# A change to a kernel

A Trainium2 kernel in raw Bass. Each change is traced through the code before it is run; then its result is given, and at the end why.

## The inputs

The reference program's inputs, by name, type and shape:

~~~text
L0_attn_x: float32 [2, 1024, 512]
L0_attn_Wq: float32 [16, 32, 32]
L0_attn_Wdkv: float32 [16, 128, 32]
L0_attn_Wuk: float32 [16, 128, 32]
L0_attn_Wuv: float32 [16, 128, 32]
L0_attn_ln_g: float32 [16, 128]
L0_attn_ln_b: float32 [16, 128]
L0_attn_Wo_h: float32 [16, 32, 32]
L0_attn_Wo: float32 [512, 512]
L0_attn_bo: float32 [512]
L0_ffn_w_gate: float32 [512, 8]
L0_ffn_wi_0: float32 [8, 512, 256]
L0_ffn_wi_1: float32 [8, 512, 256]
L0_ffn_wo: float32 [8, 256, 512]
L0_c: float32 [2, 512]
L0_wmod: float32 [512, 3072]
L1_attn_Wqkv: float32 [512, 1536]
L1_attn_bqkv: float32 [1536]
L1_attn_Wo: float32 [512, 512]
L1_attn_bo: float32 [512]
L1_ffn_W1: float32 [2048, 512]
L1_ffn_W2: float32 [512, 2048]
L1_ffn_W3: float32 [2048, 512]
L1_c: float32 [2, 512]
L1_wmod: float32 [512, 3072]
~~~

## The kernel

This version passes the check below. Parts that the changes do not touch are left out, as marked.

~~~python
from contextlib import ExitStack
import concourse.bass as bass
import numpy as np
from concourse import mybir
P = 128
B, S, D = 2, 1024, 512
TOK = B * S
NT = TOK // P
KC = D // P
H, HD, LAT = 16, 32, 128
HG = P // HD
QB = S // P
QC = 512
NH = S // QC
E, M = 8, 256
F = 2048
FC = F // P
# ... lines 18 to 28 left out
RUN = P // FC
# ... lines 30 to 33 left out
def constant_table():
# ... lines 35 to 39 left out
    while had.shape[0] < P:
        if had.shape[0] == FC:
# ... lines 42 to 58 left out
class Modulation:
    SLOTS = 8
    def __init__(self, t, sem):
# ... lines 62 to 64 left out
        self.rows = [t.at(f"mod_rows{layer}", [P, 6, D], F32, (32, 144)[layer]) for layer in range(2)]
# ... lines 66 to 74 left out
        self.s_ev, self.s_tr, self.s_chain, self.s_out = (
# ... lines 76 to 83 left out
def modulation(nc, t, m, psum, layer, prefetch=None):
    wide, sel = m.wide, m.sel
    cT, sT, t1, t2, masks, ring, s_w, rows, pick = m.cT, m.sT, m.t1, m.t2, m.masks, m.ring, m.s_w, m.rows[layer], m.pick
    s_const, s_c, s_silu, s_pick, s_ps = m.s_const, m.s_c, m.s_silu, m.s_pick, m.s_ps
    s_ev, s_tr, s_out = m.s_ev[layer], m.s_tr[layer], m.s_out[layer]
# ... lines 89 to 91 left out
    with nc.Block() as block:
        if layer == 0:
            @block.sync
            def _(sp):
                sp.dma_start(t.const[:, :], t.d_const[:, 0:C_NEG]).then_inc(s_const, 16)
                sp.dma_start(masks[:, :], t.d_const[:, C_NEG:C_TRI]).then_inc(s_const, 16)
                for l in range(2):
                    for b in range(B):
                        src = t.d_c[l][b, :].rearrange("(k p) -> p k", p=P)
                        sp.dma_start(cT[:, l, :, b], src, allow_slow_non_contiguous=True).then_inc(s_c, 16)
                m.load(nc, sp, t, 0)
                prefetch(sp)
                m.load(nc, sp, t, 1)
            @block.scalar
            def _(act):
                act.wait_ge(s_c, 64)
                nc.scalar.activation(sT[:, :], cT[:, :, :, :].rearrange("p l k b -> p (l k b)"),
                                     ACT.Silu).then_inc(s_silu, 1)
        @block.vector
        def _(dve):
# ... lines 112 to 128 left out
            for s in range(6):
                dve.wait_ge(s_ps, 6 * layer + s + 1)
                nc.vector.tensor_copy(rows[:, s, :], psum[s % 2][:, :]).then_inc(s_ev, 1)
# ... lines 132 to 146 left out
        def _(pe):
            if layer == 0:
                pe.wait_ge(s_pick, 1)
            for s in range(6):
                n = 6 * layer + s
                pe.wait_ge(s_w[n % SLOTS], 16 * (n // SLOTS + 1))
                if s >= 2:
                    pe.wait_ge(s_ev, s - 1)
                for k in range(KC):
                    mm = nc.tensor.matmul(psum[s % 2][HD * k:HD * (k + 1), :], wide[:, layer * KC + k, :],
                                          ring[n % SLOTS][:, k, :], start=True, stop=True)
                mm.then_inc(s_ps, 1)
            for n in range(2 * B):
                s = GATES[n // B]
                pe.wait_ge(s_ev, s + 1)
                nc.tensor.matmul(SPREAD[n][:, :], pick[:, n % B, :], rows[:, s, :],
                                 start=True, stop=True).then_inc(s_tr, 1)
            for i, s in enumerate(COLS):
                for j in range(KC):
                    at = (i * KC + j) * B
                    mm = nc.tensor.matmul(TURNED[:, at:at + B], rows[:, s, j * P:(j + 1) * P], pick[:, :, 0],
                                          start=True, stop=True)
            mm.then_inc(s_tr, 1)
# ... lines 170 to 185 left out
def latent_weights(nc, t, lat, sem, psum):
# ... lines 187 to 198 left out
    with nc.Block() as block:
        @block.tensor
        def _(pe):
            pe.wait_ge(s_w, 16 * 7)
            nc.tensor.matmul(psum[0][:, :], t.avg[:, :], W["dkv"][:, :], start=True, stop=True).then_inc(s_pe, 1)
            pe.wait_ge(s_dve, 1)
            for g in range(KC):
                c = slice(g * P, (g + 1) * P)
                nc.tensor.matmul(psum[1][:, c], wc[:, c], wc[:, c], start=True, stop=True)
                for i, (n, m) in enumerate(pairs):
                    nc.tensor.matmul(psum[2 + i][:, c], W[n][:, c], wg[:, c], start=True, stop=True)
                    nc.tensor.transpose(psum[4 + i][:, c], nat[m][:, c], t.ident)
                    mm = nc.tensor.matmul(psum[6][:, (i * KC + g) * HG:(i * KC + g + 1) * HG], W[n][:, c],
                                          lnb[:, g * HG:(g + 1) * HG], start=True, stop=True)
            mm.then_inc(s_pe, 1)
            pe.wait_ge(s_dve, 2)
            for i, (n, m) in enumerate(pairs):
                for g in range(KC):
                    c = slice(g * P, (g + 1) * P)
                    nc.tensor.matmul(psum[2 + i][:, c], mt[n][:, c], bdt[m][:, c], start=True, stop=True)
                    mm = nc.tensor.matmul(psum[7][:, i * KC + g:i * KC + g + 1], bdt[m][:, c],
                                          col[n][:, g:g + 1], start=True, stop=True)
            mm.then_inc(s_pe, 1)
        @block.vector
        def _(dve):
# ... lines 224 to 241 left out
            for i, (n, m) in enumerate(pairs):
                nc.vector.tensor_tensor(blk4(mt[n][:, :]), blk4(psum[2 + i][:, :]), blk, ALU.mult)
                nc.vector.tensor_copy(bdt[m][:, :], psum[4 + i][:, :])
                part = psum[6][:, i * KC * HG:(i + 1) * KC * HG].rearrange("p (g a) -> p g a", a=HG)
                link(nc.vector.tensor_tensor(own[:, :, :], part,
# ... lines 247 to 249 left out
            nc.vector.memset(own[:, 0, 0:1], 0.0).then_inc(s_dve, 1)
            dve.wait_ge(s_pe, 3)
            scale = float(LAT) ** -0.5
            link(nc.vector.tensor_scalar(t.bd_k[:, :], psum[2][:, :], scale, None, ALU.mult))
            link(nc.vector.tensor_copy(t.bd_v[:, :], psum[3][:, :]))
            link(nc.vector.tensor_scalar(t.kb[:, :], psum[7][:, 0:KC], scale, None, ALU.mult))
            link(nc.vector.tensor_copy(t.vb[:, :], psum[7][:, KC:2 * KC]))
def layer_norm(nc, ctx, t, sem, psum, x, h, layer, half, name, loaded=None, save=None, tmp=128, prefetch=None, stats_done=False, saved=None, prepare=None, mixer=None):
    xn = [t.at(f"{name}_xn{i}", [P, 4, D], F32, tmp + 8 * i) for i in range(2)]
    stats = t.stats
    mv = t.at(f"{name}_mv", [P, NT, 2], F32, tmp + 17)
    std = t.at(f"{name}_std", [P, NT], F32, tmp + 18)
    s_chain, s_var, s_std, s_xn, s_tr, s_ev, s_sv = (
        sem(f"{name}_{n}") for n in ("chain", "var", "std", "xn", "tr", "ev", "sv"))
    GR = NT // 4
    with nc.Block() as block:
        @block.sync
        def _(sp):
            if prefetch is not None:
# ... lines 269 to 279 stand in the diff
            if loaded is not None:
                dve.wait_ge(loaded, 16 * GR)
            if not stats_done:
                for i in range(NT):
                    ins = nc.vector.bn_stats(stats[:, i, :], x[:, i, :])
                link(ins)
            for i in range(NT):
                ins = nc.vector.bn_aggr(mv[:, i, :], stats[:, i, :])
            link(ins)
            nc.vector.tensor_scalar(std[:, :], mv[:, :, 1], EPS, None, ALU.add).then_inc(s_var, 1)
            dve.wait_ge(s_std, 1)
            link(nc.vector.reciprocal(std[:, :], std[:, :]))
            for g in range(GR):
                if g >= 2:
                    dve.wait_ge(s_tr, g - 1)
                for i in range(4):
                    n = 4 * g + i
                    ins = nc.vector.tensor_scalar(xn[g % 2][:, i, :], x[:, n, :], mv[:, n, 0:1], std[:, n:n + 1],
                                                  ALU.subtract, ALU.mult)
                ins.then_inc(s_xn, 1)
            if prepare is not None:
                prepare.low(nc.vector, 0)
# ... lines 302 to 313 stand in the diff
                    for i in range(4):
# ... lines 315 to 324 stand in the diff
            nc.scalar.activation(std[:, :], std[:, :], ACT.Sqrt).then_inc(s_std, 1)
# ... lines 326 to 333 stand in the diff
                for k in range(KC):
                    at = k * B + b
                    dst = h[:, b, k, (g % NH) * QC:(g % NH + 1) * QC] if half == 0 else h[:, g, k, :]
# ... lines 337 to 345 stand in the diff
    turned = [t.at(f"lat_turned{i}", [P, QC], F32, 140 + 2 * i) for i in range(2)]
    tmp = [t.at(f"lat_tmp{i}", [P, QC], F32, 144 + 2 * i) for i in range(2)]
    rt = t.at("lat_rt", [P, B * KC, QB, HG], F32, 148)
    s_y, s_prod, s_vt, s_rt, s_rtd, s_wide, s_turn, s_rb, s_kraw, s_mul, s_add, s_v, s_vev = (
        sem(f"lkv_{n}") for n in ("y", "prod", "vt", "rt", "rtd", "wide", "turn", "rb", "kraw", "mul", "add", "v",
                                  "vev"))
    N = B * KC * NH
    SUB = QC // P
    VT, PY = psum[0], psum[4:8]
    PT, PK, PV = psum[1:3], psum[3:5], psum[5:8]
    def place(n):
        i, c = divmod(n, NH)
        b, g = divmod(i, KC)
        return i, c, b, g
    with nc.Block() as block:
        @block.tensor
        def _(pe):
            def variance(n):
                i, c, _, _ = place(n)
# ... lines 365 to 443 left out
        def _(act):
            act.wait_ge(s_rt, 1)
            nc.scalar.activation(rt[:, :, :, :], rt[:, :, :, :], ACT.Sqrt).then_inc(s_rtd, 1)
            for n in range(N):
                act.wait_ge(s_turn, n + 1)
                if n >= 2:
                    act.wait_ge(s_mul, n - 1)
                nc.scalar.activation(turned[n % 2][:, :], PT[n % 2][:, :], ACT.Copy).then_inc(s_rb, 1)
                i, c, _, g = place(n)
                act.wait_ge(s_mul, n + 1)
                nc.scalar.activation(k_all[:, i, c * QC:(c + 1) * QC], tmp[n % 2][:, :], ACT.Identity,
                                     bias=t.kb[:, g:g + 1]).then_inc(s_add, 1)
class QkvLoads:
# ... lines 457 to 460 left out
    def load(self, sp, t):
        for part in range(3):
            sp.dma_start(self.w[:, part, :, :],
                         t.d_Wqkv.rearrange("(k p) n -> p k n", p=P)[:, :, part * D:(part + 1) * D]
                         ).then_inc(self.s_w, 16)
        sp.dma_start(self.bias[:, :], t.d_bqkv.rearrange("(c p) -> p c", p=P),
                     allow_slow_non_contiguous=True).then_inc(self.s_w, 16)
def project_qkv(nc, t, ld, sem, psum, h, q_all, k_all, v_all, mixer):
    w, bias, s_w = ld.w, ld.bias, ld.s_w
    w_lo = t.at("qkv_wlo", [P, 3, KC, D], FR, 128)
    w_hi = t.at("qkv_whi", [P, 3, KC, D], FR, 152)
    h_lo = t.at("qkv_hlo", [P, B, KC, S], FR, 32)
    under_q = t.at("qkv_hhi", [P, B, KC, S], FR, 0)
    s_whi, s_wlo, s_hhi, s_hlo, s_ps, s_ev, s_vb = (
        sem(f"qkv_{n}") for n in ("whi", "wlo", "hhi", "hlo", "ps", "ev", "vb"))
    GR = B * NH
    OUTS = 2 * KC + QC // P
    parts = [(i % 2, i // 2) for i in range(2 * KC)]
    def here(x, T):
        return x[:, T // NH, :, (T % NH) * QC:(T % NH + 1) * QC]
# ... lines 481 to 488 stand in the diff
                for o in range(OUTS):
                    n = T * OUTS + o
                    if T == 0 and o in (0, 1, 2 * KC):
# ... lines 492 to 497 stand in the diff
                                part, g = parts[o]
                                left, right = a[:, part, k, g * P:(g + 1) * P], z[:, k, :]
                            else:
                                at = (o - 2 * KC) * P
                                left, right = z[:, k, at:at + P], a[:, 2, k, :]
                            mm = nc.tensor.matmul(psum[n % 8][:, :], left, right,
                                                  start=(k == 0 and r == 0), stop=(k == KC - 1 and r == 2))
                    mm.then_inc(s_ps, 1)
        @block.scalar
        def _(act):
            act.wait_ge(s_w, 64)
            for T in range(GR):
                if T == GR - 1:
                    act.wait_ge(s_ps, OUTS)
                elif T:
                    act.wait_ge(s_ps, (T - 1) * OUTS + 1)
                nc.scalar.activation(high(T), here(h, T), ACT.Copy).then_inc(s_hhi, 1)
                if T == 0:
                    for part in range(3):
                        nc.scalar.activation(w_hi[:, part, :, :], w[:, part, :, :], ACT.Copy).then_inc(s_whi, 1)
        @block.vector
        def _(dve):
            def low(T):
                dve.wait_ge(s_hhi, T + 1)
                nc.vector.tensor_tensor(here(h_lo, T), here(h, T), high(T).bitcast(F32),
                                        ALU.subtract).then_inc(s_hlo, 1)
            def low_weights(part):
                dve.wait_ge(s_whi, part + 1)
# ... lines 526 to 533 stand in the diff
                b, c = divmod(T, NH)
                for o in range(OUTS):
                    n = T * OUTS + o
                    dve.wait_ge(s_ps, n + 1)
                    if o < 2 * KC:
                        part, g = parts[o]
                        nc.vector.tensor_scalar((q_all, k_all)[part][:, b * KC + g, c * QC:(c + 1) * QC],
                                                psum[n % 8][:, :], bias[:, part * KC + g:part * KC + g + 1],
                                                scale if part == 0 else 1.0, ALU.add, ALU.mult).then_inc(s_ev, 1)
                    else:
                        if n == 2 * KC:
                            dve.wait_ge(mixer.s_st, 16 * FC)
                        nc.vector.tensor_copy(v_all[:, b * KC:(b + 1) * KC, c * 4 + o - 2 * KC, :],
                                              psum[n % 8][:, :].rearrange("p (g c) -> p g c", g=KC)
                                              ).then_inc(s_ev, 1)
                    if o == 2 and T + 1 < GR:
                        low(T + 1)
HP = 2
STEPS = [(c, tb) for c in range(NH) for tb in range(4 * c + 4)]
# ... lines 553 to 578 left out
def attention(nc, ctx, t, sem, psum, q_all, k_all, v_all, stack_at, name, o_lo, o_hi, ld):
# ... lines 580 to 598 left out
    PIECE = QC // CUT
    ORDER = ring_order(2 * NI - 1)
    PLACE = {what: j for j, what in enumerate(ORDER)}
    def bank(n, what):
# ... lines 603 to 605 left out
    with nc.Block() as block:
        @block.sync
        def _(sp):
            def stack(i, p):
                sp.wait_ge(s_split, i * 6 + 6)
                for r, (x, y) in enumerate(((qh, kh), (qh, kl), (ql, kh))):
                    for part, to in ((x, qs[p]), (y, ks[p])):
                        for a in range(HP):
                            src = part[64 * p + HD * a:64 * p + HD * a + HD, :].bitcast(F32)
# ... lines 615 to 638 left out
        def _(pool):
# ... lines 640 to 645 left out
            def low(i, x, hi, lo, c):
                pool.wait_ge(s_split, i * 6 + 2)
                held()
                part = slice(c * QC, (c + 1) * QC)
                nc.gpsimd.tensor_tensor(lo[:, part], x[:, i, part], hi[:, part].bitcast(F32),
# ... lines 651 to 659 left out
            def low_part(i, c):
                pool.wait_ge(s_ohi, i * NH + c + 1)
                part = slice(c * QC, (c + 1) * QC)
                nc.gpsimd.tensor_tensor(o_lo[:, i, part], q_all[:, i, part], o_hi[:, i, part].bitcast(F32),
# ... lines 664 to 708 left out
        def _(pe):
# ... lines 710 to 717 left out
            def score1(n, u):
# ... lines 719 to 722 left out
                nc.tensor.matmul(bank(n, u)[:, 0:cols], qs[n % 2][0:3 * HD, a, q * P:(q + 1) * P],
                                 ks[n % 2][0:3 * HD, a, c * QC:c * QC + cols], start=True, stop=True).then_inc(s_s1, 1)
            def turn(n, hf):
                pe.wait_ge(s_nm, 2 * n + hf + 1)
                bank_free(n, f"turn{hf}")
                for q in range(4):
                    mm = nc.tensor.transpose(bank(n, f"turn{hf}")[:, q * P:(q + 1) * P],
# ... lines 730 to 755 left out
            def item(i, p, prev, nxt):
                n = 2 * i + p
                for h in range(PAIRS):
# ... lines 759 to 767 left out
                    if nxt is not None and AHEAD[h] and not AHEAD[h - 1]:
# ... lines 769 to 773 left out
                    if nxt is not None and h == TURN_NEXT:
                        turn(n + 1, 0)
                    for s in (2 * h - LAG, 2 * h + 1 - LAG):
                        if s >= 0:
                            pv(i, p, s)
                        elif prev is not None:
# ... lines 780 to 795 left out
        def _(act):
            def rows(i, p, hf):
                act.wait_ge(s_mt, item_base(i, p, 2) + hf + 1)
                for a in range(HP):
                    ins = nc.scalar.activation(qs[p][3 * HD:P, a, hf * QC:(hf + 1) * QC],
                                               bank(2 * i + p, f"turn{hf}")[64 + HD * a:64 + HD * a + HD, :], ACT.Copy)
                ins.then_inc(s_row, 1)
            def store(i, p, c):
                act.wait_ge(s_pv, item_base(i, p, NSTEP) + (4, 12)[c])
                if c == 0 and not (isinstance(i, int) and i == 0):
                    act.wait_ge(s_res[p], i * 64)
                nc.scalar.activation(res[p][:, c * QC:(c + 1) * QC], POD[c][:, :], ACT.Copy).then_inc(s_od, 1)
            def high_part(i, c):
                act.wait_ge(s_div, (i * NH + c + 1) * CUT)
                part = slice(c * QC, (c + 1) * QC)
                nc.scalar.activation(o_hi[:, i, part], q_all[:, i, part], ACT.Copy).then_inc(s_ohi, 1)
            def item(i, p, prev, nxt):
                for s, (c, tb) in enumerate(STEPS):
# ... lines 814 to 818 left out
                    if s >= PTS or prev is not None:
# ... lines 820 to 825 left out
                    if s == 1 and prev is not None:
                        store(*prev, 1)
                    if s == 2 * TURN_OWN + 1:
                        rows(i, p, 1)
                    if s == 3 + LAG:
                        store(i, p, 0)
                    if nxt is not None and s == 2 * TURN_NEXT + 1:
                        rows(*nxt, 0)
            for x, hi in ((q_all, qh), (k_all, kh)):
                nc.scalar.activation(hi[:, :], x[:, 0, :], ACT.Copy).then_inc(s_split, 1)
            rows(0, 0, 0)
# ... lines 837 to 843 left out
            store(NI - 1, 1, 1)
# ... lines 845 to 849 left out
        def _(dve):
            def maxima(i, p, u0, u1):
                units = S1_UNITS[0] + S1_UNITS[1]
                for u in range(u0, u1):
# ... lines 854 to 856 left out
                    here = bank(2 * i + p, u)[:, 0:n]
# ... lines 858 to 882 left out
            def share(i, c):
                for p in range(2):
                    dve.wait_ge(s_res[p], (i + 1) * 64)
                for u in range(CUT):
                    part = slice(c * QC + u * PIECE, c * QC + (u + 1) * PIECE)
                    nc.vector.reciprocal(k_all[:, i, part], k_all[:, i, part]).then_inc(s_inv, 1)
                for u in range(CUT):
                    part = slice(c * QC + u * PIECE, c * QC + (u + 1) * PIECE)
                    dve.wait_ge(s_inv, (i * NH + c) * CUT + u + 1)
                    nc.vector.tensor_tensor(q_all[:, i, part], q_all[:, i, part], k_all[:, i, part],
                                            ALU.mult).then_inc(s_div, 1)
            dve.wait_ge(s_split, 2)
            for x, hi, lo in ((q_all, qh, ql), (k_all, kh, kl)):
                for c in range(2):
                    part = slice(c * QC, (c + 1) * QC)
                    nc.vector.tensor_tensor(lo[:, part], x[:, 0, part], hi[:, part].bitcast(F32),
# ... lines 899 to 903 left out
            def body(i, last):
                for it, nxt in (((i, 0), (i, 1)), ((i, 1), None if last else (i + 1, 0))):
# ... lines 906 to 910 left out
                    if nxt is not None:
# ... lines 912 to 921 left out
            part = slice(QC, 2 * QC)
            nc.vector.tensor_tensor(o_lo[:, NI - 1, part], q_all[:, NI - 1, part], o_hi[:, NI - 1, part].bitcast(F32),
                                    ALU.subtract).then_inc(s_olo, 1)
class ProjectionLoads:
# ... lines 926 to 937 left out
    def high(self, act):
        act.wait_ge(self.s_w, 16)
        act.activation(self.wo_hi[:, :, :], self.wo[:, :, :], ACT.Copy).then_inc(self.s_whi, 1)
# ... lines 941 to 944 left out
def output_projection(nc, ctx, t, sem, psum, o_lo, o_hi, ld, layer, name, prefetch=None, late=None, late_load=None):
# ... lines 946 to 953 left out
    with nc.Block() as block:
        @block.sync
        def _(sp):
            sp.dma_start(bo[:, :], ld.d_bo.rearrange("(o n) -> o n", o=1).broadcast_to([P, D])).then_inc(s_b, 16)
            if prefetch is not None:
                prefetch(sp)
            if late is not None:
                late_load(sp)
                sp.wait_ge(s_ps, NT)
                late.load(sp, late.LATE)
        @block.tensor
        def _(pe):
            for n in range(NT):
                b, q = divmod(n, QB)
                if n >= 4:
                    pe.wait_ge(s_sum, n - 3)
                for k in range(KC):
                    for r, (o, w) in enumerate(((o_hi, wo_hi), (o_hi, wo_lo), (o_lo, wo_hi))):
                        mm = nc.tensor.matmul(psum[n % 4][:, :], o[:, b * KC + k, q * P:(q + 1) * P], w[:, k, :],
                                              start=(k == 0 and r == 0), stop=(k == KC - 1 and r == 2))
                mm.then_inc(s_ps, 1)
                if n == 0:
                    pe.wait_ge(s_vbb, 2)
                    for k in range(KC):
                        for r, (v, w) in enumerate(((vbb_hi, wo_hi), (vbb_hi, wo_lo), (vbb_lo, wo_hi))):
                            mm = nc.tensor.matmul(psum[4][:, :], v[:, k, :], w[:, k, :],
                                                  start=(k == 0 and r == 0), stop=(k == KC - 1 and r == 2))
                    mm.then_inc(s_bp, 1)
        @block.vector
        def _(dve):
            wide = t.vb[:, :].unsqueeze(2).broadcast_to([P, KC, P])
            nc.vector.tensor_copy(vbb_hi[:, :, :], wide).then_inc(s_vbb, 1)
            dve.wait_ge(s_vbb, 1)
            nc.vector.tensor_tensor(vbb_lo[:, :, :], wide, vbb_hi[:, :, :].bitcast(F32), ALU.subtract).then_inc(s_vbb, 1)
            dve.wait_ge(s_bp, 1)
            dve.wait_ge(s_b, 16)
            nc.vector.tensor_tensor(shift[:, :], psum[4][:, :], bo[:, :], ALU.add).then_inc(s_shift, 1)
            dve.wait_ge(s_shift, 1)
            for n in range(NT):
                dve.wait_ge(s_ps, n + 1)
                if n >= TMPS:
                    dve.wait_ge(s_add, n - TMPS + 1)
                nc.vector.tensor_tensor(tmp[n % TMPS][:, :], psum[n % 4][:, :], shift[:, :], ALU.add).then_inc(s_sum, 1)
                dve.wait_ge(s_sum, n + 1)
                nc.vector.tensor_tensor(tmp[n % TMPS][:, :], tmp[n % TMPS][:, :], t.gate[:, layer, 0, n // QB, :],
                                        ALU.mult).then_inc(s_tmp, 1)
                if n >= 3:
                    dve.wait_ge(s_add, n - 2)
                    nc.vector.bn_stats(t.stats[:, n - 3, :], x[:, n - 3, :]).then_inc(s_stats, 1)
            dve.wait_ge(s_add, NT)
            for n in range(NT - 3, NT):
                nc.vector.bn_stats(t.stats[:, n, :], x[:, n, :]).then_inc(s_stats, 1)
        @block.gpsimd
        def _(pool):
            for n in range(NT):
                if n % 4 == 0:
                    pool.wait_ge(s_x[n // 4], 16)
                pool.wait_ge(s_tmp, n + 1)
                nc.gpsimd.tensor_tensor(x[:, n, :], x[:, n, :], tmp[n % TMPS][:, :], ALU.add).then_inc(s_add, 1)
class SparseExperts:
# ... lines 1014 to 1026 left out
        self.s_saved, self.s_early, self.s_whi, self.s_wlo = (
            sem(f"moe_{n}") for n in ("saved", "early", "whi", "wlo"))
        self.s_wi = [sem(f"moe_wi{i}") for i in range(E)]
        self.d_const = t.d_const
    def load(self, sp, experts):
        for e in experts:
            sp.dma_start(self.raw[e][:, :], self.d_wi[e].rearrange("p k w m -> p (k w m)")).then_inc(self.s_wi[e], 16)
    def high(self, act, group):
        for e in self.GROUPS[group]:
            act.wait_ge(self.s_wi[e], 16)
            if e in self.EARLY:
                act.wait_ge(self.s_saved, 16)
            act.activation(self.hi[:, e, :], self.raw[e][:, :], ACT.Copy).then_inc(self.s_whi, 1)
    def low(self, dve, group):
        for e in self.GROUPS[group]:
            dve.wait_ge(self.s_whi, self.ORDER.index(e) + 1)
            dve.tensor_tensor(self.lo[:, e, :], self.raw[e][:, :], self.hi[:, e, :].bitcast(F32),
                              ALU.subtract).then_inc(self.s_wlo, 1)
    def early(self, sp):
# ... lines 1046 to 1052 stand in the diff
        self.d_w2, self.d_turned, self.d_const = d_w2, d_turned, t.d_const
        self.s_across, self.s_done, self.s_ev, self.s_st, *self.s_in = t.s_mix
    def load(self, sp):
# ... lines 1056 to 1072 stand in the diff
                     self.rows[:, u, :]).then_inc(self.s_st, 16)
def sparse_experts(nc, t, sem, psum, moe, h, x, d_res, mixer):
    W, R = moe.WORK, moe.ROUTE
    tri = moe.const[:, 0:P]
    upto = moe.const[:, C_LE - C_TRI:C_LE - C_TRI + E * E].rearrange("p (a b) -> p a b", a=E)
    steps = moe.const[:, C_STEP - C_TRI:C_STEP - C_TRI + P]
    NP = 2 * NT
    tokens = moe.const[:, C_TOK - C_TRI:C_TOK - C_TRI + NP]
    beyond = moe.const[:, C_TOK - C_TRI + NP:C_TOK - C_TRI + NP + TILES]
    CH = 8
    stage = [t.at(f"moe_stage{i}", [P, D], F32, 160 + 2 * i) for i in range(3)]
    logit_rows = t.at("rt_rows", [P, QC], F32, R + 6)
    lg = t.at("rt_logits", [P, NT, E], F32, R)
    cmp_ = t.at("rt_cmp", [P, NT, E], F32, R + 0.5)
    rank = t.at("rt_rank", [P, NT, E], F32, R + 1)
    picks = t.at("rt_picks", [P, 2, NT, E], F32, R + 1.5)
    both = t.at("rt_both", [P, NT, E], F32, R + 2.5)
    place = t.at("rt_place", [P, NT, E], F32, R + 3)
    picked = t.at("rt_picked", [P, 2, NT, E], F32, R + 8)
# ... lines 1092 to 1096 left out
    which = t.at("rt_which", [P, TILES], F32, R + 1)
# ... lines 1098 to 1132 left out
    with nc.Block() as block:
        @block.sync
        def _(sp):
# ... lines 1136 to 1159 left out
            mixer.load(sp)
        @block.tensor
        def _(pe):
# ... lines 1163 to 1234 left out
                mm.then_inc(s_down, 1)
            pe.wait_ge(s_exp, 1)
            pe.wait_ge(moe.s_wlo, E)
            turn(0)
            turn(1)
            for j in range(TILES + 2):
                if j < TILES:
                    up(j)
                if 1 <= j <= TILES:
                    turn_hidden(j - 1)
                if j + 2 < TILES:
                    turn(j + 2)
                if j >= 2:
                    down(j - 2)
            for n in range(NT):
                pe.wait_ge(s_got[n // 4], 32)
                if n >= 4:
                    pe.wait_ge(s_new, n - 3)
# ... lines 1253 to 1258 stand in the diff
            act.wait_ge(s_logit, 1)
            nc.scalar.activation(logit_rows[:, :], psum[0][:, :], ACT.Copy).then_inc(s_lrow, 1)
            moe.high(nc.scalar, 2)
            for n in range(NT):
                act.wait_ge(s_turn, n + 1)
                if n >= 3:
                    act.wait_ge(s_kept[n % 3], 16 * (n // 3))
                nc.scalar.activation(stage[n % 3][:, :], TURN[n % 4][:, :], ACT.Copy).then_inc(s_row, 1)
            act.wait_ge(s_d, 1)
            nc.scalar.activation(ex, m2, ACT.Exp).then_inc(s_e, 1)
            moe.high(nc.scalar, 3)
            def x_high(j):
                act.wait_ge(s_xt, j + 1)
                if j >= 2:
                    act.wait_ge(s_up, j - 1)
                nc.scalar.activation(xt_hi[j % 2][:, :, :].rearrange("p k q -> p (k q)"), XT[j % 2][:, :],
                                     ACT.Copy).then_inc(s_xhi, 1)
            def down_high(j):
                act.wait_ge(s_wo[j % 3], 16 * (j // 3 + 1))
                nc.scalar.activation(wo_hi[j % 3][:, :, :].rearrange("p c d -> p (c d)"), wo_raw[j % 3][:, :],
                                     ACT.Copy).then_inc(s_ohi, 1)
# ... lines 1280 to 1284 left out
            def hidden_high(j):
                act.wait_ge(s_ht, j + 1)
                if j >= 2:
                    act.wait_ge(s_down, j - 1)
                nc.scalar.activation(ht_hi[j % 2][:, :], HT[j % 2][:, 0:M], ACT.Copy).then_inc(s_hhi, 1)
            def evict(j):
                act.wait_ge(s_down, j + 1)
                if j >= 2:
                    act.wait_ge(s_st[j % 2], 16 * (j // 2))
                nc.scalar.activation(out[j % 2][:, :], OUT[j % 2][:, :], ACT.Copy,
                                     scale=wts[:, j:j + 1]).then_inc(s_out, 1)
            x_high(0)
            x_high(1)
            act.wait_ge(s_wts, 1)
            for j in range(TILES + 2):
                if j < TILES:
                    down_high(j)
                    silu(j)
                if 1 <= j <= TILES:
                    hidden_high(j - 1)
                if j + 2 < TILES:
# ... lines 1306 to 1311 stand in the diff
            tt, v = nc.vector.tensor_tensor, nc.vector
            moe.low(nc.vector, 1)
            dve.wait_ge(s_lg, 1)
            link(v.tensor_copy(lg[:, :, :].rearrange("p (T q) e -> p q T e", q=4),
                               psum[1][:, :].rearrange("p (q T c) -> p q T c", q=4, T=4)[:, :, :, 0:E]))
            link(v.memset(rank[:, :, :], 0.0))
            for e in range(E):
                one = lg[:, :, e:e + 1]
                ins = tt(cmp_[:, :, 0:e + 1], one.broadcast_to([P, NT, e + 1]), lg[:, :, 0:e + 1], ALU.is_gt)
                if e + 1 < E:
                    ins = tt(cmp_[:, :, e + 1:E], one.broadcast_to([P, NT, E - e - 1]), lg[:, :, e + 1:E], ALU.is_ge)
                link(ins)
                link(tt(rank[:, :, :], rank[:, :, :], cmp_[:, :, :], ALU.add))
            v.tensor_scalar(both[:, :, :], rank[:, :, :], 2.0, None, ALU.is_lt).then_inc(s_both, 1)
            link(v.tensor_scalar(picks[:, 0, :, :], rank[:, :, :], 0.0, None, ALU.is_equal))
            link(v.tensor_scalar(picks[:, 1, :, :], rank[:, :, :], 1.0, None, ALU.is_equal))
            dve.wait_ge(s_both, 1)
            v.tensor_reduce(count, both[:, :, :].rearrange("p n e -> p e n"), AX.X, ALU.add).then_inc(s_both, 1)
# ... lines 1330 to 1428 left out
        def _(pool):
            pool.wait_ge(s_table, 1)
            for s in range(2):
                part = slice(s * NT, (s + 1) * NT)
                nc.gpsimd.tensor_tensor(filed[:, part, 0, :], table[:, part, :],
                                        tokens[:, part].unsqueeze(2).broadcast_to([P, NT, TILES]), ALU.mult).then_inc(s_filed, 1)
            for i in range(3):
                pool.wait_ge(s_kept[i], 16 * ((NT - i + 2) // 3))
            pool.wait_ge(s_ids, 2)
            AHEAD = 7
            for i in range(TILES + AHEAD):
                j = i - AHEAD
                if i < TILES:
                    if i >= RING:
                        pool.wait_ge(s_xt, i - RING + 1)
                    nc.gpsimd.indirect_dma_start(row[i % RING][:, :], None, moe.d_rows[:, :],
                                                 bass.IndirectOffsetOnAxis(ap=ids[:, i:i + 1], axis=0)
                                                 ).then_inc(s_in[i % RING], 16)
                if j >= 0:
                    pool.wait_ge(s_out, j + 1)
                    nc.gpsimd.indirect_dma_start(moe.d_outs[:, :],
                                                 bass.IndirectOffsetOnAxis(ap=seats[:, j:j + 1], axis=0),
                                                 out[j % 2][:, :], None).then_inc(s_st[j % 2], 16)
# ... lines 1452 to 1460 left out
        for which, src in enumerate(srcs):
# ... lines 1462 to 1464 left out
def feed_forward(nc, ctx, t, sem, psum, h, h_lo, h_hi, x, bufs, sources, layer, name, at0, d_gates=None):
# ... lines 1466 to 1478 left out
    gated = d_gates is not None
    SUB = QC // P
    GR = TOK // QC
    PER = 2 * GR
# ... lines 1483 to 1493 left out
    with nc.Block() as block:
        @block.sync
        def _(sp):
            def gates(i, jj, T):
                if not (isinstance(i, int) and i == 0 and jj == 0):
                    sp.wait_ge(s_prod, chunk(i, GR * jj + T, 0) - 6)
                src = d_gates.rearrange("(t n) e q -> e t n q", n=SUB)[2 * i + jj, T:T + 1, :, :]
                sp.dma_start(gb[T][:, :].rearrange("p (n q) -> p n q", n=SUB),
                             src.broadcast_to([P, SUB, P])).then_inc(s_g[T], 16)
            def body(i, first, last):
                for jj in range(2):
                    if gated:
                        for T in range(GR):
                            gates(i, jj, T)
                    if not (first and jj == 0) and not (last and jj == 1):
                        sp.wait_ge(s_down, chunk(i, GR * jj, 0))
                        bufs.load(nc, 1 - jj, sources(2 * i + jj + 1))
            loop(nc.sync, body)
        @block.tensor
        def _(pe):
            def up(i, g, c):
                jj, T = divmod(g, GR)
# ... lines 1516 to 1522 left out
                for which, bank in ((0, UP0), (1, UP1)):
                    whi, wlo = parts(bufs.hi, which, jj), parts(bufs.lo, which, jj)
                    for k in range(KC):
                        col = slice(c * P, (c + 1) * P)
                        for r, (w, z) in enumerate(((whi, h_hi), (whi, h_lo), (wlo, h_hi))):
                            mm = nc.tensor.matmul(bank[c][:, :], w[:, k, col], z[:, T, k, :],
                                                  start=(k == 0 and r == 0), stop=(k == KC - 1 and r == 2))
                mm.then_inc(s_up, 1)
            def down(i, g, c):
                jj, T = divmod(g, GR)
# ... lines 1533 to 1544 left out
            def body(i, first, last):
                for g in range(PER):
# ... lines 1547 to 1549 left out
                    elif not first:
# ... lines 1551 to 1556 left out
        def _(act):
            def weights(i, jj, which):
                if which == 0:
                    act.wait_ge(bufs.s_w[jj], i * 48 + 48)
                nc.scalar.activation(bufs.hi[jj][:, which, :], bufs.raw[jj][:, which, :],
                                     ACT.Copy).then_inc(s_whi, 1)
# ... lines 1563 to 1567 left out
            def high(i, g, c):
                act.wait_ge(s_prod if gated else s_mul, chunk(i, g, c) + 1)
                nc.scalar.activation(hid_hi[c][:, :], hid[c][:, :], ACT.Copy).then_inc(s_hi, 1)
            def body(i, first, last):
                for g in range(PER):
# ... lines 1573 to 1575 left out
                    jj, T = divmod(g, GR)
# ... lines 1577 to 1580 left out
            for T in range(GR):
                if T == 1:
                    weights(0, 0, 2)
                nc.scalar.activation(h_hi[:, T, :, :], h[:, T, :, :], ACT.Copy).then_inc(s_hh, 1)
            loop(nc.scalar, body)
        @block.vector
        def _(dve):
# ... lines 1588 to 1591 left out
            def product(i, g, c):
# ... lines 1593 to 1598 left out
                if gated:
                    jj, T = divmod(g, GR)
# ... lines 1601 to 1604 left out
            def residual(i, g, final=False):
                T = g % GR
# ... lines 1607 to 1622 left out
            def body(i, first, last):
                for g in range(PER):
                    product(i, g, 0)
                    if g:
                        residual(i, g - 1, last and gated and g > GR)
                    elif not first:
                        residual(i - 1, PER - 1)
                    product(i, g, 1)
                    jj, T = divmod(g, GR)
# ... lines 1632 to 1635 left out
            for T in range(GR):
# ... lines 1637 to 1644 left out
        def _(pool):
            def body(i, first, last):
                for g in range(PER):
                    for c in range(2):
                        pool.wait_ge(s_hi, chunk(i, g, c) + 1)
                        nc.gpsimd.sem_inc(s_seen, 1)
                        nc.gpsimd.tensor_tensor(hid_lo[c][:, :], hid[c][:, :],
                                                hid_hi[c][:, :].bitcast(F32), ALU.subtract).then_inc(s_lo, 1)
            loop(nc.gpsimd, body)
def ffn_weights(nc, ctx, t, sem, psum, wd, nat, s_nat, store):
    s_had, s_hev, s_dev, s_st = (sem(f"fw_{n}") for n in ("had", "hev", "dev", "stored"))
    NBL = F // (2 * P)
    with nc.Block() as block:
        @block.sync
        def _(sp):
            for j in range(NBL):
                sp.wait_ge(s_hev, j + 1)
                sp.wait_ge(s_dev, j + 1)
                sp.dma_start(store[j, :, :, :], wd[:, 2 * j:2 * j + 2, :]).then_inc(s_st, 16)
        @block.tensor
        def _(pe):
            for c in range(FC):
                pe.wait_ge(s_nat, 16 * 4)
                if c >= 8:
                    pe.wait_ge(s_dev if c % 2 else s_hev, c // 2 - 3)
                nc.tensor.matmul(psum[c % 8][:, :], t.had, nat[:, c, :], start=True, stop=True).then_inc(s_had, 1)
        @block.scalar
        def _(act):
            for c in range(0, FC, 2):
                act.wait_ge(s_had, c + 1)
                nc.scalar.activation(wd[:, c, :], psum[c % 8][:, :], ACT.Copy).then_inc(s_hev, 1)
        @block.vector
        def _(dve):
            for c in range(1, FC, 2):
                dve.wait_ge(s_had, c + 1)
                nc.vector.tensor_copy(wd[:, c, :], psum[c % 8][:, :]).then_inc(s_dev, 1)
# ... lines 1681 to 1683 left out
def build(nc, d, d_const, d_out):
    ctx = ExitStack()
    with ctx:
# ... lines 1687 to 1696 left out
        t.s_mix = [ctx.enter_context(nc.semaphore(f"mix_{n}")) for n in ("across", "done", "ev", "st", "in0", "in1", "in2", "in3")]
        t.s_proj = [[ctx.enter_context(nc.semaphore(f"proj{layer}_{n}"))
                     for n in ("w", "b", "whi", "wlo", *(f"x{g}" for g in range(NT // 4)))] for layer in range(2)]
        psum = [ctx.enter_context(nc.psum_tensor(f"bank{i}", [P, QC], F32)) for i in range(8)]
# ... lines 1701 to 1715 left out
        def at(name, shape, dt, kib):
            return nc.alloc_sbuf_tensor_at(name, shape, dt, offset=base + int(kib * 1024))
        t.at = at
# ... lines 1719 to 1728 left out
        d_turned = nc.dram_tensor("ffn_turned", [P, FC, D], F32, kind="Internal").ap()
# ... lines 1730 to 1736 left out
                def _(sp):
                    sp.dma_start(d_y, x[:, :, :]).then_inc(s, 16)
                    sp.wait_ge(s, 16)
# ... lines 1740 to 1742 left out
            def _(dve):
                nc.vector.memset(t.eps[:, :], EPS).then_inc(s_eps, 1)
                dve.wait_ge(s_eps, 1)
# ... lines 1746 to 1750 left out
                def _(sp):
                    sp.sem_clear(range(numbers[0], numbers[-1] + 1))
# ... lines 1753 to 1763 left out
        modulation(nc, t, mod, psum, 0, prefetch=first_loads)
# ... lines 1765 to 1781 left out
        mixer = RowMixer(t, d["L1_ffn_W2"], d_turned)
        sparse_experts(nc, t, sem, psum, moe, h, x, d_res, mixer)
# ... lines 1784 to 1786 left out
        layer_norm(nc, ctx, t, sem, psum, x, h, 1, 0, "ln1a", save=d_res, tmp=64, stats_done=True, mixer=mixer,
# ... lines 1788 to 1790 left out
        project_qkv(nc, t, qkv, sem, psum, h, q_all, k_all, v_all, mixer)
# ... lines 1792 to 1795 left out
        nat, s_nat = region("ffn_nat", 64, [P, FC, D]), sem("ffn_nat_loaded")
# ... lines 1797 to 1800 left out
        wd = region("ffn_wd", 96, [P, FC, D])
# ... lines 1802 to 1820 left out
def laid_out(name, a):
# ... lines 1822 to 1831 left out
    if name == "L1_ffn_W2":
        return a.reshape(D, FC, P // RUN, RUN).transpose(1, 3, 2, 0).reshape(P, FC, D)
# ... lines 1834 to 1853 left out
~~~

## The check

Each version is built for the chip and then run in the instruction-level simulator with its race detector on. The run must end, and the outputs must be finite and agree with the reference within bounds. A version can fail by a data race, a semaphore race, a deadlock, NaN or inf, wrong values, a read of memory that it has not written, or a refusal by the build. The simulator fills memory that was never written with NaN and refuses most reads of bytes that still belong to an earlier tile. The race detector takes semaphore waits and drains, with what follows from them, as order. Queue order serves between TensorE's matmuls and transposes, except in the row-tile case below; on another engine it does not order a compute instruction's write after an earlier compute instruction's read, whatever the distance. It also counts as data races, when nothing orders them, two engines on one PSUM bank and 32-partition quadrant, reads included; two matmuls from different row tiles of one tiling mode into one bank and quadrant; and two Pool instructions in which different Q7 cores both read or both write the same 16 partitions, the cores being counted from each operand's start partition. A wait on an engine's compute instruction covers its earlier compute instructions. Most reads of SBUF or PSUM bytes last written under another tensor's name are refused, padding included.

## Change 1, to the kernel above

~~~diff
--- before.py
+++ after.py
@@ -269,11 +269,11 @@
                 prefetch()
             if save is not None:
                 sp.dma_start(save, x[:, :, :]).then_inc(s_sv if saved is None else saved, 16)
-                if mixer is not None:
-                    for u in range(FC):
-                        mixer.store(sp, u)
                 if saved is None:
                     sp.wait_ge(s_sv, 16)
+                if mixer is not None:
+                    for u in range(mixer.SECOND):
+                        mixer.store(sp, u)
         @block.vector
         def _(dve):
             link = chained(dve, s_chain)
@@ -302,12 +302,12 @@
         @block.tensor
         def _(pe):
             if mixer is not None:
-                for u in range(mixer.BEFORE):
-                    mixer.mix(nc.tensor, psum[4:8], u)
+                for u in range(mixer.FIRST, mixer.SECOND):
+                    mixer.mix(nc.tensor, psum[4 + u % 4], u)
             for g in range(GR):
                 pe.wait_ge(s_xn, g + 1)
                 if g == 1 and mixer is not None:
-                    pe.wait_ge(mixer.s_ev, mixer.BEFORE)
+                    pe.wait_ge(mixer.s_ev, mixer.SECOND)
                 if g >= 2:
                     pe.wait_ge(s_ev, 4 * (g - 1))
                 for k in range(KC):
@@ -315,10 +315,6 @@
                         mm = nc.tensor.transpose(psum[4 * (g % 2) + k][:, i * P:(i + 1) * P],
                                                  xn[g % 2][:, i, k * P:(k + 1) * P], t.ident)
                 mm.then_inc(s_tr, 1)
-            if mixer is not None:
-                pe.wait_ge(s_ev, KC * (GR - 1))
-                for u in range(mixer.BEFORE, FC):
-                    mixer.mix(nc.tensor, psum[0:4], u)
         @block.scalar
         def _(act):
             act.wait_ge(s_var, 1)
@@ -326,8 +322,8 @@
             if prepare is not None:
                 prepare.high(nc.scalar, 0)
             if mixer is not None:
-                for u in range(mixer.BEFORE):
-                    mixer.keep(nc.scalar, psum[4:8], u)
+                for u in range(mixer.FIRST, mixer.SECOND):
+                    mixer.keep(nc.scalar, psum[4 + u % 4], u)
             for g in range(GR):
                 act.wait_ge(s_tr, g + 1)
                 b = g // NH
@@ -337,9 +333,6 @@
                     nc.scalar.activation(dst, psum[4 * (g % 2) + k][:, :],
                                          ACT.Identity, scale=t.mod[:, layer, 2 * half + 1, at:at + 1],
                                          bias=t.mod[:, layer, 2 * half, at:at + 1]).then_inc(s_ev, 1)
-            if mixer is not None:
-                for u in range(mixer.BEFORE, FC):
-                    mixer.keep(nc.scalar, psum[0:4], u)
 def latent_keys_values(nc, ctx, t, sem, psum, h, k_all, v_all):
     prod = [t.at(f"lat_prod{i}", [P, QC], F32, 128 + 2 * i) for i in range(4)]
     wide = [t.at(f"lat_wide{i}", [P, QC // P, HG, HD], F32, 136 + 2 * i) for i in range(2)]
@@ -481,8 +474,14 @@
     def high(T):
         return here(under_q, T + 1) if T + 1 < GR else here(h_lo, 0)
     with nc.Block() as block:
+        @block.sync
+        def _(sp):
+            for u in range(mixer.SECOND, FC):
+                mixer.store(sp, u)
         @block.tensor
         def _(pe):
+            for u in range(mixer.SECOND, FC):
+                mixer.mix(nc.tensor, psum[u - mixer.SECOND + 1], u)
             for T in range(GR):
                 pe.wait_ge(s_hlo, T + 1)
                 hi, lo = high(T), here(h_lo, T)
@@ -492,6 +491,8 @@
                         pe.wait_ge(s_wlo, (1, 2, 3)[(0, 1, 2 * KC).index(o)])
                     if n >= 8:
                         pe.wait_ge(s_ev, n - 7)
+                    elif n:
+                        pe.wait_ge(mixer.s_ev, mixer.SECOND + n)
                     for k in range(KC):
                         for r, (a, z) in enumerate(((w_hi, hi), (w_hi, lo), (w_lo, hi))):
                             if o < 2 * KC:
@@ -526,8 +527,13 @@
                 nc.vector.tensor_tensor(w_lo[:, part, :, :], w[:, part, :, :], w_hi[:, part, :, :].bitcast(F32),
                                         ALU.subtract).then_inc(s_wlo, 1)
             scale = float(HD) ** -0.5
+            for u in range(mixer.SECOND, mixer.SECOND + 4):
+                mixer.keep_late(nc.vector, psum[u - mixer.SECOND + 1], u)
             low(0)
-            for part in range(3):
+            low_weights(0)
+            for u in range(mixer.SECOND + 4, FC):
+                mixer.keep_late(nc.vector, psum[u - mixer.SECOND + 1], u)
+            for part in range(1, 3):
                 low_weights(part)
             nc.vector.tensor_copy(t.vb[:, :], bias[:, 2 * KC:3 * KC]).then_inc(s_vb, 1)
             for T in range(GR):
@@ -1046,7 +1052,7 @@
         sp.dma_start(self.wg[:, :, :], self.d_wgate).then_inc(self.s_early, 16)
         sp.dma_start(self.const[:, :], self.d_const[:, C_TRI:C_END]).then_inc(self.s_early, 16)
 class RowMixer:
-    BEFORE = 9
+    FIRST, SECOND = 5, 9
     def __init__(self, t, d_w2, d_turned):
         self.rows = t.at("mix_rows", [P, FC, D], F32, 96)
         self.across = t.at("mix_across", [P, P], F32, 156)
@@ -1056,17 +1062,20 @@
         sp.dma_start(self.across[:, :], self.d_const[:, C_ACROSS:C_ALL]).then_inc(self.s_across, 16)
         for g in range(4):
             sp.dma_start(self.rows[:, 4 * g:4 * g + 4, :], self.d_w2[:, 4 * g:4 * g + 4, :]).then_inc(self.s_in[g], 16)
-    def mix(self, pe, banks, u):
+    def mix(self, pe, bank, u):
         if u == 0:
             pe.wait_ge(self.s_across, 16)
         if u % 4 == 0:
             pe.wait_ge(self.s_in[u // 4], 16)
-        if u >= 4:
+        if 4 <= u < self.SECOND:
             pe.wait_ge(self.s_ev, u - 3)
-        pe.matmul(banks[u % 4][:, :], self.across[:, :], self.rows[:, u, :], start=True, stop=True).then_inc(self.s_done, 1)
-    def keep(self, act, banks, u):
+        pe.matmul(bank[:, :], self.across[:, :], self.rows[:, u, :], start=True, stop=True).then_inc(self.s_done, 1)
+    def keep(self, act, bank, u):
         act.wait_ge(self.s_done, u + 1)
-        act.activation(self.rows[:, u, :], banks[u % 4][:, :], ACT.Copy).then_inc(self.s_ev, 1)
+        act.activation(self.rows[:, u, :], bank[:, :], ACT.Copy).then_inc(self.s_ev, 1)
+    def keep_late(self, dve, bank, u):
+        dve.wait_ge(self.s_done, u + 1)
+        dve.tensor_copy(self.rows[:, u, :], bank[:, :]).then_inc(self.s_ev, 1)
     def store(self, sp, u):
         sp.wait_ge(self.s_ev, u + 1)
         sp.dma_start(self.d_turned[RUN * u:RUN * (u + 1), :, :].rearrange("r c d -> c r d"),
@@ -1253,6 +1262,8 @@
                 for s in range(2):
                     mm = nc.tensor.matmul(SUM[n % 4][:, :], t.ident, got[s][:, n, :], start=(s == 0), stop=(s == 1))
                 mm.then_inc(s_sum, 1)
+            for u in range(mixer.FIRST):
+                mixer.mix(nc.tensor, psum[4 + u % 4], u)
         @block.scalar
         def _(act):
             moe.high(nc.scalar, 1)
@@ -1306,6 +1317,8 @@
                     x_high(j + 2)
                 if j >= 2:
                     evict(j - 2)
+            for u in range(mixer.FIRST):
+                mixer.keep(nc.scalar, psum[4 + u % 4], u)
         @block.vector
         def _(dve):
             link = chained(dve, s_chain)
~~~

### Trace

1. The diff, hunk by hunk.
- `layer_norm` sync: the `s_sv` wait moves ahead of the row stores, which now cover u in 0..8.
- `layer_norm` tensor: mixes u = 5..8 into `psum[4 + u % 4]`. Group 1 waits for `mixer.s_ev` 9, and the trailing mixes into banks 0..3 go, with their `s_ev` wait.
- `layer_norm` scalar: keeps 5..8, and the trailing keeps go.
- `project_qkv`: a new sync block stores 9..15. PE mixes 9..15 into banks 1..7. PE waits on `mixer.s_ev` for n = 1..7. DVE runs `keep_late` for 9..12, then 13..15.
- `RowMixer`: `FIRST, SECOND = 5, 9`; `mix` and `keep` take one bank; `mix` waits on `s_ev` only for 4 <= u < 9; `keep_late` is new.
- `sparse_experts`: PE mixes 0..4 into banks 4,5,6,7,4 at its end, and ACT keeps them at its end.

2. Counts. FC = 2048/128 = 16, with u = 0..4, 5..8 and 9..15, so each row is mixed, kept and stored once. `s_done` and `s_ev` both end at 16, and `s_st` ends at 16·16. That meets `dve.wait_ge(mixer.s_st, 16 * FC)` at n = 8, which guards the `v_all` write.

3. `sparse_experts`. u = 0 waits `s_across` 16 and `s_in[0]` 16; u = 4 waits `s_in[1]` and `s_ev` 1, so bank 4 is free of keep 0. `mixer.load(sp)` is issued in this same block, so the waits can be met provided the unseen earlier SP lines finish as before. Do banks 4..7 clash with `SUM[n % 4]`, which DVE may still be reading for n = 12..15? The definition of `SUM` is in a left-out range, so this stays undecided. The other PSUM work there is behind `s_got`: the gathered rows come from outputs that ACT had already evicted.

4. `layer_norm`. u = 5 goes to bank 5 and waits `s_ev` 2 (keep 1 done, also bank 5). u = 6 goes to bank 6 after 3, u = 7 to bank 7 after 4, and u = 8 to bank 4 after 5 (keep 4). Group 0 transposes use banks 0..3. Group 1 uses 4..7, and `pe.wait_ge(mixer.s_ev, mixer.SECOND)` holds it until keep 8 is complete. ACT runs keeps 5..8 before its first `s_tr` wait, and PE issues the mixes before waiting on `s_xn`, so no cycle appears. The removed `s_ev` wait belonged to the removed mixes into banks 0..3. Stores 0..8 each wait `s_ev` u + 1.

5. `project_qkv`, PSUM. Mix u writes bank u − 8: u = 9 bank 1, u = 12 bank 4, u = 15 bank 7. For n = 1 the wait is `s_ev` 10, which is keep 9 on bank 1; for n = 4 it is 13, keep 12 on bank 4; for n = 7 it is 16, keep 15 on bank 7. From n = 8 the `s_ev` of the projection governs; n = 0 uses bank 0, which no mix touches here. PSUM reuse inside this block is sound.

6. `project_qkv`, progress. PE mixes need only `s_in[2]`, already waited for at u = 8, and `s_in[3]` at u = 12. DVE keeps 9..12, does `low(0)` and `low_weights(0)`, then keeps 13..15. PE at n = 0 needs `s_hlo` 1 and `s_wlo` 1, both produced before the second batch of keeps; nothing earlier depends on n = 0. `s_whi` 1 comes from ACT without PE. No deadlock. `keep_late` reads one PSUM tensor and writes fp32 to SBUF, legal for the VectorE.

7. `project_qkv`, rows. Row u occupies 2 KiB from 96 + 2u KiB, so rows 9..15 lie in 114..128 KiB. The new qkv buffers are `under_q` 0..32, `h_lo` 32..64, `w_lo` 128..152 and `w_hi` 152..176. None meets the rows, and the `s_st` wait protects them from `v_all`.

8. `project_qkv`, stationary operand. Each late mix also reads `self.across[:, :]`, which is `t.at("mix_across", [P, P], F32, 156)`: 128·4 = 512 bytes, 156..156.5 KiB. `w_hi` is `t.at("qkv_whi", [P, 3, KC, D], FR, 152)`; part 0 is 4·512·4 = 8192 bytes, 152..160 KiB. The ranges overlap, on all 128 partitions. In the k index, 156 KiB is exactly the start of `w_hi[:, 0, 2, :]`, so the first 128 columns of that slice lie on `across`.

9. Does something hold ACT back from writing there? ACT does `act.wait_ge(s_w, 64)`, then `activation(high(T), here(h, T), ACT.Copy)` for T = 0 with no other wait, then `activation(w_hi[:, part, :, :], w[:, part, :, :], ACT.Copy)` for part 0. `s_w` is raised only by the four loads in `QkvLoads.load`. No wait on `mixer.s_done`, `mixer.s_ev` or anything from PE stands before it; `act.wait_ge(s_ps, ...)` first appears at T = 1. On the PE side, mixes 9..15 precede `pe.wait_ge(s_hlo, 1)` and none waits on `s_whi` or `s_wlo`. The read and the write are therefore unordered. The Trainium skill states that engines run in parallel and synchronize only through semaphores, so program position supplies nothing here.

10. Could the old version have had the same overlap? There all 16 mixes ended inside `layer_norm`, and ACT's last keeps waited for them on `s_done` 16, so ACT's later `w_hi` write was ordered after every read of `across`. The change moves seven reads past that point. ACT's last keep now waits for `s_done` 9 only, which covers u = 8 and none of the late mixes.

11. Form of the failure. The high copy for T = 0 is 4·512 = 2048 elements, about 1.9 µs, so the write to `w_hi` can start while the seven N = 512 fp32 matmuls still run. If ACT wins against a later mix, that mix would read bytes under another name. However, the write conflicts already with the reads of u = 9 onward, whichever lands first.

12. Forecast. The certain fault is the ACT write of `qkv_whi` part 0 against PE's reads of `mix_across`, unordered on every schedule. A refused read of renamed bytes is possible only on some schedules and comes second; the `SUM` banks remain undecided. A data race in SBUF is expected first.

Verdict before the run: it fails with a data race (chance of passing: 4 in 100).

### Result

The version failed with a data race.

~~~text
RaceCondition: Single-core race (core 0)
WRITE(qkv_whi_13126) without proper synchronization with prior op READ(mix_across_7535) which is PE instruction #3145, but this WRITE is only synchronized with PE instructions through #3143.
Prior Instruction I-13149 :  PE Matmult out=[dt.float32@bank2_set:[[512, 128], [1, 512]]] in=[dt.float32@mix_rows_7534_set+5120:[[8192, 128], [1, 512]], dt.float32@mix_across_7535_set:[[128, 128], [1, 128]]] start_tensor_calc=True stop_tensor_calc=True tile_size=(128, 128) tile_position=(0, 0)  update:S[mix_done]++1
Current Instruction I-13790 : ACT Activation out=[dt.float32r@qkv_whi_13126_set:[[6144, 128], [1, 2048]]] in=[dt.float32@wqkv_12919_set:[[6144, 128], [1, 2048]], 0, 1, 0] func=ActivationFunctionType.Copy  update:S[qkv_whi]++1
~~~

## Trying a fix

Steps 8 and 9 found it: `qkv_whi` at 152 KiB covers `mix_across` at 156, and ACT's copy of part 0 waits on nothing from PE's late mixes. The message's row offset 5120 = 10·512 and bank2 name u = 10. ACT needs `mixer.s_done` at FC before the first `w_hi` copy.

~~~diff
--- before.py
+++ after.py
@@ -515,4 +515,5 @@
                 nc.scalar.activation(high(T), here(h, T), ACT.Copy).then_inc(s_hhi, 1)
                 if T == 0:
+                    act.wait_ge(mixer.s_done, FC)
                     for part in range(3):
                         nc.scalar.activation(w_hi[:, part, :, :], w[:, part, :, :], ACT.Copy).then_inc(s_whi, 1)
~~~

The sixteenth `s_done` increment follows every read of `across`, so all three `w_hi` copies come after the late mixes. No cycle arises: those mixes wait only for `s_in`, not for ACT or a late keep, and DVE keeps 9..12 need only `s_done`. `high(0)` stays ahead of the wait. What remains is an overlap with a left-out address, or a fault after this point that the stop hid; both look small. Chance of passing: 89 in 100.

The patched version passed the check.

The passing run confirms that order was the fault's remedy: with `act.wait_ge(mixer.s_done, FC)`, ACT's copies into `w_hi` follow all sixteen mixes, and no deadlock arises. The patch cures the overlap in time and keeps the change's placement of mixes, keeps and stores. It gives up running those copies beside the late mixes. Placing `mix_across` on bytes that no other buffer takes before the last mix has read it would also remove this conflict. The patched version was not run on a chip.

## Why change 1 failed

Engines are ordered only by semaphores, a rule of the Trainium skill (the architecture page); the addresses come from the code. Before the change, ACT's own `keep` of u = 15 waited `s_done` 16 ahead of any `w_hi` write, and so protected `across`. A chip could be harmed: weights could replace the mixing matrix during a mix (not run).

The trace in hindsight. The forecast was right. Steps 8 and 9 decided it, and step 10 names the lost order correctly.

Step 3 left `SUM` against banks 4..7 open because its definition is left out; the patched version keeps those lines, so the check has no objection there. The possible read under another name, in steps 11 and 12, goes with the new wait: ACT can no longer write `w_hi` before a late mix has read `across`.

To carry over. When work moves into a later block, compare the addresses of every operand it reads or writes, constants included, with the buffers that are in use there, and check that waits still order every conflicting access against the moved work.
